# A change to a kernel

A Trainium2 kernel in raw Bass. Each change is traced through the code before it is run; then its result is given, and at the end why.

## The inputs

From the reference program:

~~~python
kernel_name = 'mk_vit_tower_d2_tok_img256_r4_e4b103'
~~~

The reference program's inputs, by name, type and shape:

~~~text
x: float32 [4, 3, 224, 224]
L0_tok_ln1_g: float32 [192]
L0_tok_ln1_b: float32 [192]
L0_tok_W1: float32 [192, 64]
L0_tok_b1: float32 [64]
L0_tok_ln2_g: float32 [64]
L0_tok_ln2_b: float32 [64]
L0_tok_Wp1: float32 [64, 64]
L0_tok_bp1: float32 [64]
L0_tok_lnp_g: float32 [64]
L0_tok_lnp_b: float32 [64]
L0_tok_Wp2: float32 [64, 64]
L0_tok_bp2: float32 [64]
L0_attn_wq: float32 [64, 64]
L0_attn_wk: float32 [64, 64]
L0_attn_wv: float32 [64, 64]
L0_attn_wa: float32 [64, 128]
L0_attn_wg: float32 [64, 64]
L0_attn_wo: float32 [64, 64]
L0_attn_gn_weight: float32 [64]
L0_attn_gn_bias: float32 [64]
L0_attn_bias: float32 [64]
L0_ffn_sW1: float32 [64, 64]
L0_ffn_sb1: float32 [64]
L0_ffn_sW2: float32 [64, 128]
L0_ffn_sb2: float32 [128]
L0_ffn_sW3: float32 [128, 64]
L0_ffn_sb3: float32 [64]
L0_ffn_eW1: float32 [4, 64, 128]
L0_ffn_eb1: float32 [4, 128]
L0_ffn_eW2: float32 [4, 128, 64]
L0_ffn_eb2: float32 [4, 64]
L0_ffn_eW3: float32 [4, 64, 64]
L0_ffn_eb3: float32 [4, 64]
L0_ffn_gW: float32 [64, 4]
L0_ffn_gb: float32 [4]
L1_attn_Q: float32 [8, 32, 64]
L1_attn_K: float32 [8, 32, 64]
L1_attn_VO: float32 [8, 64, 64]
L1_ffn_router_w: float32 [8, 64]
L1_ffn_w1: float32 [8, 64, 64]
L1_ffn_b1: float32 [8, 64]
L1_ffn_w2: float32 [8, 64, 64]
L1_ffn_b2: float32 [8, 64]
~~~

## The kernel

This version passes the check below. Parts that the changes do not touch are left out, as marked.

~~~python
from contextlib import ExitStack
import numpy as np
import concourse.bass as bass
from concourse import mybir
from concourse.alu_op_type import AluOpType as ALU
F32 = mybir.dt.float32
F32R = mybir.dt.float32r
ACT = mybir.ActivationFunctionType
AX = mybir.AxisListType
B, C, IMG, PS = 4, 3, 224, 8
NP = IMG // PS
TOK = NP * NP
HALF = TOK // 2
HCOL = NP // 2
D = 64
FEAT = C * PS * PS
KF = FEAT // 2
REP = 3
EPS = 1e-5
T = 112
NT = TOK // T
HEADS, R = 8, 32
HG = 4
NH = B * HEADS
TURN = 1
LEAD = 15
E0, E1 = 4, 8
# ... lines 28 to 33 stand in the diff
class Tally:
    def __init__(self, start=0):
        self.n, self.reg = start, 0
    def one(self):
        self.n += 1
        return 1
    def now(self):
        return self.reg + self.n
    def next(self):
        return self.reg + self.n + 1
def repeat(engine, start, stop, per, body):
    before = {t: t.n for t in per}
    with engine.Fori(start, stop) as i:
        for t, k in per.items():
            t.reg = (i - start) * k if start else i * k
        body(i)
        for t, k in per.items():
            assert t.n - before[t] == k, (t.n - before[t], k)
    for t, k in per.items():
        t.n, t.reg = before[t] + k * (stop - start), 0
TABLE_A = [("ident", 128), ("w1", 2 * D), ("ln1_g", 2), ("ln1_b", 2), ("b1", 1),
# ... lines 55 to 58 left out
           ("qk", 2 * 2 * 2 * 128), ("vo", HEADS * D), ("fold", D), ("e63", 1),
# ... lines 60 to 62 left out
TABLE_B = [("ident", 128), ("center", 128), ("mean", 128), ("router", 2 * E1), ("mw1", PAIRS * 128),
           ("mw2", PAIRS * D), ("mb2", 128), ("sel1", E1 * 128), ("idx1", E1), ("mb1", PAIRS)]
def columns(table):
    at, out = 0, {}
    for name, n in table:
        out[name] = (at, at + n)
        at += n
    return out, at
COLS_A, WIDTH_A = columns(TABLE_A)
EARLY_A = COLS_A["wp1"][0]
COLS_B, WIDTH_B = columns(TABLE_B)
def build(nc, x, table_a, table_b, out):
    ctx = ExitStack()
    with ctx:
        def sem(name):
            return ctx.enter_context(nc.semaphore(name))
        def sb(stack, name, shape, dt=F32):
            return stack.enter_context(nc.sbuf_tensor(name, shape, dt))
        wb = sb(ctx, "wb", [128, WIDTH_B])
        H = sb(ctx, "H", [128, B, HALF])
        xhat = sb(ctx, "xhat", [128, B, HALF])
        eps = sb(ctx, "eps", [128, 1])
        VB = sb(ctx, "VB", [128, HEADS, 2 * D + 2])
        XV = sb(ctx, "XV", [T, B, NT, D])
        reg1 = ExitStack()
        state = sb(reg1, "state", [128, B, HALF])
        act = sb(reg1, "act", [128, B, HALF])
# ... lines 90 to 102 left out
        xhl0 = sb(reg1, "xhl0", [128, B, 2, HALF], F32R)
        xs0 = sb(reg1, "xs0", [128, B, TOK], F32R)
        ew1r = sb(reg1, "ew1r", [128, 2, E0, 128], F32R)
        h1 = sb(reg1, "h1", [128, E0, 2, HALF])
        h2 = sb(reg1, "h2", [128, E0 // 2, 2, HALF])
        s1 = sb(reg1, "s1", [128, HALF])
        s2 = sb(reg1, "s2", [128, 2, HALF])
        gate0 = Gate(lambda n, shape, dt=F32: sb(reg1, n, shape, dt), E0)
        wT0 = sb(reg1, "wT0", [96, HALF], F32R)
        reg1.close()
        reg1 = ExitStack()
        QKH = sb(reg1, "QKH", [128, 2, B * 2, TOK], F32R)
        QKL = sb(reg1, "QKL", [128, 2, B * 2, TOK], F32R)
        reg2 = ExitStack()
        wa = sb(reg2, "wa", [128, WIDTH_A])
        XF = sb(reg2, "XF", [D, B, TOK])
        sq = sb(reg2, "sq", [128, B, HALF])
        rs = sb(reg2, "rs", [128, B, HALF])
        reg2.close()
        reg2 = ExitStack()
# ... lines 123 to 137 stand in the diff
        reg1.close()
        reg1 = ExitStack()
        sqm = sb(reg1, "sqm", [128, B, HALF])
        rsm = sb(reg1, "rsm", [128, B, HALF])
        wT1 = sb(reg1, "wT1", [96, B, HALF], F32R)
        mb2r = sb(reg1, "mb2r", [96, 2, 128], F32R)
        sel1r = sb(reg1, "sel1r", [96, PAIRS, 2, 128], F32R)
        mw1r = sb(reg1, "mw1r", [128, 2, PAIRS, 128], F32R)
        gate1 = Gate(lambda n, shape, dt=F32: sb(reg1, n, shape, dt), E1)
        xhl1 = sb(reg1, "xhl1", [128, B, 2, HALF], F32R)
        xs1 = sb(reg1, "xs1", [128, B, TOK], F32R)
        g1 = sb(reg1, "g1", [128, B, PAIRS, 2, HALF])
        Y = sb(reg1, "Y", [128, B, HALF])
# ... lines 151 to 153 left out
        P = ctx.enter_context(nc.psum_tensor("P", [128, 8, 512], F32))
        def bank(n, w=HALF):
            return P[:, n, 0:w]
        def A(name, rows=128):
            lo, hi = COLS_A[name]
            return wa[0:rows, lo:hi]
        def Bt(name, rows=128):
            lo, hi = COLS_B[name]
            return wb[0:rows, lo:hi]
        def col(name, n=0, rows=128):
            lo = COLS_A[name][0] + n
            return wa[0:rows, lo:lo + 1]
# ... lines 166 to 169 left out
        TOK2, POOL3, GATE, MOE0, ATT, MOE1 = range(6)
        pixels_in, wa_in, wb_in = sem("pixels_in"), sem("wa_in"), sem("wb_in")
        xf_in = [sem(f"xf_in{b}") for b in range(B)]
        vec_step, act_step = sem("vec_step"), sem("act_step")
# ... lines 174 to 180 left out
        centred, squared, var_full, rstd_ready, normed = (sem("centred"), sem("squared"), sem("var_full"),
                                                          sem("rstd_ready"), sem("normed"))
        main_full, t1_ready, silu_ready, h0_ready = sem("main_full"), sem("t1_ready"), sem("silu_ready"), sem("h0_ready")
        h_ready = sem("h_ready")
        logits_full, expo_in, expo_out, gates_ready = (sem("logits_full"), sem("expo_in"), sem("expo_out"),
# ... lines 186 to 188 left out
        qk_full, qk_hi, qk_lo = sem("qk_full"), sem("qk_hi"), sem("qk_lo")
# ... lines 190 to 194 left out
        max_full, max_done, mhl_ready = sem("max_full"), sem("max_done"), sem("mhl_ready")
        turn_full, turn_done = sem("turn_full"), sem("turn_done")
        st_full, exp_done, av_done, ctx_done = sem("st_full"), sem("exp_done"), sem("av_done"), sem("ctx_done")
        proj_full, proj_done = sem("proj_full"), sem("proj_done")
# ... lines 199 to 202 left out
        OUT_PARTS = ((0, 4), (4, OC))
# ... lines 204 to 237 left out
        def _(sync):
# ... lines 239 to 244 left out
            def stack_parts(split, xhl, xs, done):
                for b in range(B):
                    sync.wait_ge(split, b + 1)
                    for h in range(2):
                        for part in range(2):
                            sync.dma_start(xs[part * D:(part + 1) * D, b, h * HALF:(h + 1) * HALF].bitcast(F32),
                                           xhl[h * D:(h + 1) * D, b, part, :].bitcast(F32)).then_inc(done[b], 16)
            stack_parts(split0, xhl0, xs0, xs0_in)
            for b in range(B):
                sync.wait_ge(normed, 4 * ATT + b + 1)
                for h in range(2):
                    sync.dma_start(XF[:, b, h * HALF:(h + 1) * HALF],
                                   xhat[h * D:(h + 1) * D, b, :]).then_inc(xf_in[b], 16)
            def fill_stacks(i, s):
                rows = slice(s * R, (s + 1) * R)
# ... lines 260 to 264 left out
            def fill_values(b, group, s):
                sync.dma_start(XVs[:, s, :], XV[:, b, :, :].rearrange("p t d -> p (t d)")).then_inc(value_in[s], 16)
                sync.dma_start(VBs[:, s, :], VB[:, group * 4 + s, :]).then_inc(value_in[s], 16)
# ... lines 268 to 273 left out
            sync.wait_ge(qk_lo, 8)
# ... lines 275 to 282 left out
            def heads(i, b, group):
                for s in range(4):
# ... lines 285 to 289 left out
                    sync.wait_ge(proj_full, 4 * i + s + 1)
# ... lines 291 to 300 left out
            rows = out.rearrange("b (k i h j cd) d -> b i k h j (cd d)", k=REP, i=NP, h=2, j=OJ)
            for b in range(B):
                sync.wait_ge(hid_done, HID["out", b, 1] + 1)
                for j in range(OJ):
                    for k in range(REP):
                        sync.dma_start(rows[b, :, k, :, j, :], OT[j * NP:(j + 1) * NP, b, :, :]).then_inc(stored[b], 16)
# ... lines 307 to 309 left out
        def _(scalar):
            scalar.dma_start(wa[:, 0:EARLY_A], table_a[:, 0:EARLY_A]).then_inc(wa_in, 16)
            steps = Tally()
# ... lines 313 to 320 left out
            def tokens_out(g, p):
                scalar.wait_ge(patch_full, g + 1)
                nc.scalar.activation(
                    state.rearrange("p b (j i) -> p b j i", i=NP)[:, :, bass.ds(2 * g, 2), :].rearrange("p b j i -> p j b i"),
                    P[:, 4 + p, 0:2 * T].rearrange("p (j b i) -> p j b i", j=2, b=B), ACT.Identity,
# ... lines 326 to 338 left out
            repeat(scalar, 0, 2, {}, two)
# ... lines 340 to 343 left out
            def norm(S):
                for b in range(2):
                    scalar.wait_ge(centred, 4 * S + b + 1)
                    nc.scalar.activation(square_buf(S)[:, b, :], bank(b), ACT.Square).then_inc(squared, 1)
                for b in range(B):
                    scalar.wait_ge(var_full, 4 * S + b + 1)
                    nc.scalar.activation(rstd_buf(S)[:, b, :], bank(4 + b), ACT.Ln, bias=eps[:, :]).then_inc(act_step, steps.one())
                for b in range(B):
                    scalar.wait_ge(act_step, steps.now() - (B - 1 - b))
                    nc.scalar.activation(rstd_buf(S)[:, b, :], rstd_buf(S)[:, b, :], ACT.Exp, scale=-0.5).then_inc(rstd_ready, 1)
            norm(TOK2)
            for b in range(B):
                scalar.wait_ge(main_full, b + 1)
                nc.scalar.activation(state[:, b, :], bank(b), ACT.Identity, bias=col("bp1")).then_inc(t1_ready, 1)
            norm(POOL3)
            for b in range(B):
                scalar.wait_ge(normed, 4 * POOL3 + b + 1)
                nc.scalar.activation(act[:, b, :], xhat[:, b, :], ACT.Silu, bias=col("lnp_b"), scale=col("lnp_g"))\
                  .then_inc(silu_ready, 1)
            for b in range(B):
                scalar.wait_ge(main_full, B + b + 1)
                nc.scalar.activation(H[:, b, :], bank(b), ACT.Identity, bias=col("bp2")).then_inc(h0_ready, 1)
            norm(GATE)
            for b in range(B):
                scalar.wait_ge(main_full, 2 * B + b + 1)
                nc.scalar.activation(act[:, b, :], bank(b), ACT.Silu).then_inc(silu_ready, 1)
            norm(MOE0)
            def high_parts(S, xhl):
                for b in range(B):
                    scalar.wait_ge(normed, 4 * S + b + 1)
                    nc.scalar.activation(xhl[:, b, 0, :], xhat[:, b, :], ACT.Copy).then_inc(high_done, 1)
            high_parts(MOE0, xhl0)
            def exponents(gate, n):
                src, dst = (gate.dif, gate.ex) if n == 0 else (gate.d21, gate.e21)
                nc.scalar.activation(dst, src, ACT.Exp).then_inc(expo_out, 1)
            def hidden(key, dst, func, bias=None, rows=128, width=HALF):
                k = HID[key]
                scalar.wait_ge(hid_full, k + 1)
                nc.scalar.activation(dst, P[0:rows, ring(k)[0], 0:width], func, **({} if bias is None else dict(bias=bias)))\
                  .then_inc(hid_done, 1)
            for b in range(B + 1):
                if b >= 1:
# ... lines 386 to 399 stand in the diff
                    if b == 0:
                        scalar.wait_ge(expo_in, 1)
                        exponents(gate0, 0)
                    for e in range(E0):
                        for h in range(2):
                            hidden(("l1", b, e, h), h1[:, e, h, :], ACT.Relu, col("eb1", e))
            norm(ATT)
            for b in range(B):
# ... lines 408 to 417 stand in the diff
                scalar.wait_ge(st_full, k + 1)
                if not first:
                    scalar.wait_ge(av_done, k - 1)
                nc.scalar.activation(PT[:, p, :].rearrange("p (c n) -> p c n", c=2), P[0:T, 2 + 2 * p:4 + 2 * p, 0:HALF],
                                     ACT.Exp, scale=float(D) ** -0.5).then_inc(exp_done, 1)
            def context_out(n, first):
# ... lines 424 to 430 stand in the diff
                        n, step = 4 * i + s, 7 * s + u
                        exp_tile(7 * n + u, step % 2, first and step < 2)
                        if u == 0 and not (first and s == 0):
                            context_out(n - 1, first and s == 1)
            four_heads(0, True)
            repeat(scalar, 1, 8, {}, four_heads)
            context_out(NH - 1, False)
            norm(MOE1)
            high_parts(MOE1, xhl1)
            scalar.wait_ge(expo_in, 3)
            exponents(gate1, 0)
            def rows_out_of(b, part):
                c0, c1 = OUT_PARTS[part]
                k = HID["out", b, part]
                scalar.wait_ge(hid_full, k + 1)
                nc.scalar.activation(OT[:, b, :, :].rearrange("p h (c d) -> p h c d", d=D)[:, :, c0:c1, :],
                                     P[0:OJ * NP, ring(k)[0], 0:(c1 - c0) * 128].rearrange("p (c h d) -> p h c d", h=2, d=D),
                                     ACT.Copy).then_inc(hid_done, 1)
            def gelus(b):
                for p in range(PAIRS):
                    for h in range(2):
                        hidden(("g1", b, p, h), g1[:, b, p, h, :], ACT.Gelu, Bt("mb1")[:, p:p + 1])
            for b in range(3):
                gelus(b)
            for b in range(B):
                hidden(("wT1", b), wT1[:, b, :], ACT.Copy, rows=96)
            gelus(3)
            for b in range(B):
                for part in range(2):
                    rows_out_of(b, part)
        @block.gpsimd
        def _(pool):
            def heads(i):
                for s in (1, 2):
                    pool.wait_ge(proj_done, 4 * i + s + 1)
                    if s == 2:
                        pool.wait_ge(sums, 2 * i + 1)
                    nc.gpsimd.tensor_tensor(acc[:, s - 1, :], acc[:, 0, :] if s == 2 else part[:, 0, :],
                                                  part[:, s, :], ALU.add).then_inc(sums, 1)
            heads(0)
            repeat(pool, 1, 2 * B, {}, heads)
        @block.tensor
        def _(pe):
            def mm(dst, lhsT, rhs, start=True, stop=True, **more):
                return nc.tensor.matmul(dst, lhsT, rhs, start=start, stop=stop, **more)
            pe.wait_ge(wa_in, 16)
            def turn(g, p):
                pe.wait_ge(xn_ready, g + 1)
                for q in range(4):
                    for k in range(2):
                        last = nc.tensor.transpose(P[0:KF, 2 * p + k, q * T:(q + 1) * T], xn[:, p, q, k * KF:(k + 1) * KF],
                                                   A("ident", T)[:, 0:T])
                last.then_inc(turned, 1)
            def project(g, p):
                pe.wait_ge(xT_ready, 2 * g + 2)
                w1 = A("w1", KF).rearrange("p (k d) -> p k d", k=2)
                for k in range(2):
                    for h in range(2):
                        last = mm(P[h * D:(h + 1) * D, 4 + p, 0:2 * T], w1[:, k, :], xT[:, p, k, 2 * T * h:2 * T * (h + 1)],
                                  k == 0, k == 1)
                last.then_inc(patch_full, 1)
# ... lines 492 to 499 left out
            def norm(S, src, source, count):
                for b in range(B):
                    pe.wait_ge(source, count(b))
                    mm(bank(b), Bt("center"), src[:, b, :]).then_inc(centred, 1)
                for b in range(B):
# ... lines 505 to 508 left out
                    mm(bank(4 + b), Bt("mean"), square_buf(S)[:, b, :]).then_inc(var_full, 1)
            pe.wait_ge(wb_in, 32)
            for h in range(2):
                last = mm(P[h * D:(h + 1) * D, 7, 0:HEADS * D], A("fold", D), A("vo", D))
            last.then_inc(vo_full, 1)
            pe.wait_ge(vb_ready, 1)
            norm(TOK2, state, t0_done, lambda b: GROUPS)
            for b in range(B):
                pe.wait_ge(normed, 4 * TOK2 + b + 1)
                mm(bank(b), A("wp1"), xhat[:, b, :]).then_inc(main_full, 1)
            norm(POOL3, state, t1_ready, lambda b: b + 1)
            for b in range(B):
                pe.wait_ge(silu_ready, b + 1)
                mm(bank(b), A("wp2"), act[:, b, :]).then_inc(main_full, 1)
            norm(GATE, H, h0_ready, lambda b: b + 1)
            for b in range(B):
                pe.wait_ge(normed, 4 * GATE + b + 1)
                mm(bank(b), A("wg"), xhat[:, b, :]).then_inc(main_full, 1)
            pe.wait_ge(woy_ready, 1)
            for b in range(B):
                pe.wait_ge(silu_ready, B + b + 1)
                mm(bank(4 + b), woy[:, :], act[:, b, :]).then_inc(main_full, 1)
            norm(MOE0, H, h_ready, lambda b: b + 1)
            def logits(weights, E, S):
                for b in range(B):
                    pe.wait_ge(normed, 4 * S + b + 1)
                    if b == 0:
                        pe.wait_ge(rstd_ready, 4 * S + 1)
                    for ct in range(NGT):
                        at = (b * NGT + ct) * 2 * E
                        last = mm(P[0:GT, 4, at:at + 2 * E], xhat[:, b, ct * GT:(ct + 1) * GT], weights)
                last.then_inc(logits_full, 1)
# ... lines 541 to 546 left out
            def gate_rows(key, wsp, b, first):
                n = bank_of(key, first)
                for ct in range(NGT):
                    last = nc.tensor.transpose(P[0:96, n, ct * GT:(ct + 1) * GT], wsp[:, b * NGT + ct, :].bitcast(F32),
                                               Bt("ident", GT)[:, 0:GT])
                last.then_inc(hid_full, 1)
# ... lines 553 to 555 left out
            def first_layer(b):
                mm(bank(bank_of(("s1", b), 0)), A("sw1"), xhat[:, b, :]).then_inc(hid_full, 1)
# ... lines 558 to 560 left out
                for e in range(E0):
                    for h in range(2):
                        n = bank_of(("l1", b, e, h), 0)
                        for part in range(2):
                            last = mm(bank(n), ew1r[:, part, e, :], xs0[:, b, h * HALF:(h + 1) * HALF], part == 0, part == 1)
                        last.then_inc(hid_full, 1)
            def broadcast_gate(sel, rows, n):
                first, banks = wbc_banks(n)
                if n >= first + len(banks):
                    pe.wait_ge(wbc_done, n - len(banks) + 1)
                mm(bank(banks[(n - first) % len(banks)]), sel, rows).then_inc(wbc_full, 1)
            logits(A("gw"), E0, MOE0)
            first_layer(0)
            for b in range(B):
                for p in range(E0 // 2):
                    pe.wait_ge(hid_done, HID["l1", b, 2 * p + 1, 1] + 1)
                    for h in range(2):
                        n = bank_of(("l2", b, p, h), 0)
                        for e in range(2):
                            last = mm(P[e * D:(e + 1) * D, n, 0:HALF], ew2[:, 2 * p + e, :], h1[:, 2 * p + e, h, :])
                        last.then_inc(hid_full, 1)
                pe.wait_ge(hid_done, HID["s1", b] + 1)
                for h in range(2):
                    mm(bank(bank_of(("s2", b, h), 0)), sw2[:, h, :], s1[:, :]).then_inc(hid_full, 1)
                if b == 0:
                    pe.wait_ge(gates_ready, 1)
                gate_rows(("wT", b), gate0.wsp, b, 0)
# ... lines 588 to 594 left out
                if b >= 1:
                    pe.wait_ge(h_ready, B + b)
                for part in range(2):
                    mm(bank(7), eb3r[:, part, :], wT0[:, :], part == 0, False, skip_group_check=True)
                for h in range(2):
                    mm(P[h * D:(h + 1) * D, 7, 0:HALF], A("sw3"), s2[:, h, :], False, False, skip_group_check=True)
                for m in range(E0):
                    if m + 2 < E0:
                        broadcast_gate(sel0r[:, 1, m, :], wT0[:, :], E0 * b + m + 2)
                    pe.wait_ge(wbc_done, E0 * b + m + 1)
                    h = m % 2
                    last = mm(P[h * D:(h + 1) * D, 7, 0:HALF], ew3[:, m // 2, :], h2[:, m // 2, h, :], False,
                              m // 2 == E0 // 2 - 1, skip_group_check=True)
                last.then_inc(moe_full, 1)
            norm(ATT, H, h_ready, lambda b: B + b + 1)
            qk = A("qk").rearrange("p (q g h n) -> p q g h n", q=2, g=2, h=2)
            for b in range(B):
                pe.wait_ge(normed, 4 * ATT + b + 1)
# ... lines 613 to 624 stand in the diff
            pe.wait_ge(qk_lo, 8 * B)
            def max_tile(i, s, t, c, first=False):
                if t == 0 and c == 0:
                    pe.wait_ge(slot_in[s], 96 * (i + 1))
                if not first:
                    pe.wait_ge(max_done, 14 * (4 * i + s) + 2 * t + c - 1)
                mm(P[0:T, c, 0:HALF], Qs[0:96, s, t * T:(t + 1) * T], Ks[0:96, s, c * HALF:(c + 1) * HALF]).then_inc(max_full, 1)
            def max_turn(i, s):
                pe.wait_ge(mhl_ready, 4 * i + s + 1)
                nc.tensor.transpose(P[0:2 * NT, 7, 0:T], mhl[:, :].bitcast(F32), Bt("ident", T)[:, 0:T]).then_inc(turn_full, 1)
            def score_tile(i, s, u, p, first):
                k = 7 * (4 * i + s) + u
                if u == 0:
                    pe.wait_ge(mrow_in[s], 16 * (i + 1))
                if not first:
                    pe.wait_ge(exp_done, k - 1)
                for c in range(2):
                    last = mm(P[0:T, 2 + 2 * p + c, 0:HALF], Ks[:, s, u * T:(u + 1) * T], Qs[:, s, c * HALF:(c + 1) * HALF])
                last.then_inc(st_full, 1)
            def context_tile(i, s, u, p, first):
                n = 4 * i + s
                if u == 0:
                    pe.wait_ge(value_in[s], 32 * (i + 1))
# ... lines 648 to 668 stand in the diff
                        step = 7 * s + u
                        ahead = step + LEAD
# ... lines 671 to 676 stand in the diff
                            if not (first and s < 2):
                                pe.wait_ge(proj_done, 4 * i + s - 1)
                            max_turn(i + (s == 3), (s + 1) % 4)
                        if not (first and step == 0):
                            before = step - 1
# ... lines 682 to 689 stand in the diff
                    max_turn(0, 0)
                for c in range(2):
                    max_tile(0, j // 7, j % 7, c, j == 0)
            four_heads(0, first=True)
# ... lines 694 to 710 stand in the diff
            def turn_out(b, part):
                if part == 0:
                    pe.wait_ge(h_ready, 3 * B + b + 1)
                n = bank_of(("out", b, part), HID1)
                c0, c1 = OUT_PARTS[part]
                for c in range(c0, c1):
                    w = OJ * NP
                    last = nc.tensor.transpose(P[0:w, n, (c - c0) * 128:(c - c0 + 1) * 128], Y[:, b, c * w:(c + 1) * w], Bt("ident"))
                last.then_inc(hid_full, 1)
            def hidden_layer(b):
                pe.wait_ge(xs1_in[b], 64)
                for p in range(PAIRS):
                    for h in range(2):
                        n = bank_of(("g1", b, p, h), HID1)
                        for part in range(2):
                            last = mm(bank(n), mw1r[:, part, p, :], xs1[:, b, h * HALF:(h + 1) * HALF], part == 0, part == 1)
                        last.then_inc(hid_full, 1)
# ... lines 728 to 733 left out
            mw2 = Bt("mw2").rearrange("p (e n) -> p e n", e=PAIRS)
# ... lines 735 to 743 left out
            for b in range(B):
                sums = MOE1_BANKS[b % 2]
                if b >= 2:
                    pe.wait_ge(h_ready, 3 * B + b - 1)
                for part in range(2):
                    mm(bank(sums), mb2r[:, part, :], wT1[:, b, :], part == 0, False, skip_group_check=True)
                for e in range(2 * PAIRS):
# ... lines 751 to 755 left out
                    last = mm(P[h * D:(h + 1) * D, sums, 0:HALF], mw2[:, e // 2, :], g1[:, b, e // 2, h, :], False,
                              e // 2 == PAIRS - 1, skip_group_check=True)
                last.then_inc(moe_full, 1)
                if b == 0:
                    hidden_layer(3)
            for part in range(2):
                turn_out(B - 1, part)
        @block.vector
        def _(vector):
            steps = Tally()
            def own():
                vector.wait_ge(vec_step, steps.now())
            nc.vector.memset(eps[:, :], EPS).then_inc(eps_set, 1)
            nc.vector.memset(VB[:, :, :], 0.0).then_inc(vec_step, steps.one())
            nc.vector.memset(XV[:, :, :, :], 1.0)
            def pixels(g, q):
                return X.rearrange("p c r w -> p (c r) w")[:, :, bass.ds((q // 2 * HCOL + 2 * g + q % 2) * PS, PS)]
            def stats(g, p):
                for q in range(4):
                    nc.vector.bn_stats(bst[:, p, q, :], pixels(g, q)).then_inc(vec_step, steps.one())
            def moments(g, p):
                for q in range(4):
                    last = nc.vector.bn_aggr(mv[:, p, q, :], bst[:, p, q, :])
                last.then_inc(stats_ready, 1)
            def apply(g, p):
                vector.wait_ge(sd_ready, g + 1)
                nc.vector.reciprocal(ri[:, p, :], sd[:, p, :]).then_inc(vec_step, steps.one())
                own()
                for q in range(4):
                    last = nc.vector.tensor_scalar(xn[:, p, q, :].rearrange("p (r w) -> p r w", w=PS), pixels(g, q),
                                                   mv[:, p, q, 0:1], ri[:, p, q:q + 1], ALU.subtract, ALU.mult)
                last.then_inc(xn_ready, 1)
# ... lines 788 to 806 left out
            for h in range(2):
                part_ = slice(h * D, (h + 1) * D)
                at = h * (D + 1)
                nc.vector.tensor_copy(VB[part_, :, at:at + D], P[part_, 7, 0:HEADS * D].rearrange("p (e d) -> p e d", d=D))
                last = nc.vector.tensor_copy(VB[part_, :, at + D], wa[part_, COLS_A["e63"][0]:COLS_A["e63"][1]].broadcast_to([D, HEADS]))
            last.then_inc(vb_ready, 1)
            nc.vector.tensor_scalar(ycol[:, :], col("gn_w"), 0.0, col("gn_b"), ALU.mult, ALU.add).then_inc(vec_step, steps.one())
            own()
            nc.vector.tensor_scalar(woy[:, :], A("wo"), ycol[:, :], None, ALU.mult).then_inc(woy_ready, 1)
            nc.vector.tensor_copy(sel0r[:, :, :, :], A("sel0", 96).rearrange("p (e h n) -> p e h n", e=E0 // 2, h=2)).then_inc(sel0_ready, 1)
            nc.vector.memset(gate0.wsp[:, :, :].bitcast(F32), 0.0).then_inc(vec_step, steps.one())
            def split_weights(hi, lo, w):
                nc.vector.tensor_copy(hi, w).then_inc(vec_step, steps.one())
# ... lines 820 to 823 left out
            def norm(S, xhl=None, split=None, between=None):
                for b in range(2, B):
                    vector.wait_ge(centred, 4 * S + b + 1)
                    nc.vector.tensor_copy(xhat[:, b, :], bank(b)).then_inc(vec_step, steps.one())
# ... lines 828 to 836 left out
                for b in range(B):
                    vector.wait_ge(rstd_ready, 4 * S + b + 1)
                    ins = nc.vector.tensor_tensor(xhat[:, b, :], bank(b), rstd_buf(S)[:, b, :], ALU.mult)
                    if S == TOK2:
                        ins.then_inc(vec_step, steps.one())
                        own()
                        ins = nc.vector.tensor_scalar(xhat[:, b, :], xhat[:, b, :], col("ln2_g"), col("ln2_b"), ALU.mult, ALU.add)
                    ins.then_inc(normed, 1)
# ... lines 845 to 851 left out
            for b in range(B):
                vector.wait_ge(main_full, 3 * B + b + 1)
                nc.vector.scalar_tensor_tensor(H[:, b, :], bank(4 + b), col("abias"), H[:, b, :], ALU.add, ALU.add)\
                  .then_inc(h_ready, 1)
            norm(MOE0, xhl0, split0)
            def tt(o, a, b_, op):
                nc.vector.tensor_tensor(o, a, b_, op).then_inc(vec_step, steps.one())
                own()
            def reduce(o, a, op):
                nc.vector.tensor_reduce(o, a, AX.X, op).then_inc(vec_step, steps.one())
                own()
            def gating(gate, E, bias, idx, pair_softmax, asked):
                N = B * NGT * 2
                wide = [GT, N, E]
                def over(r):
                    return r.unsqueeze(2).broadcast_to(wide)
                vector.wait_ge(logits_full, asked["logits"])
                lg = P[0:GT, 4, 0:N * E].rearrange("p (n e) -> p n e", e=E)
                if bias is not None:
                    tt(gate.a[:, :, :], lg, bias.unsqueeze(1).broadcast_to(wide), ALU.add)
                    lg = gate.a[:, :, :]
                reduce(gate.m[:, :], lg, ALU.max)
                nc.vector.tensor_tensor(gate.dif, lg, over(gate.m[:, :]), ALU.subtract).then_inc(expo_in, 1)
                vector.wait_ge(expo_out, asked["exp"])
                reduce(gate.m[:, :], gate.ex, ALU.add)
                nc.vector.reciprocal(gate.m[:, :], gate.m[:, :]).then_inc(vec_step, steps.one())
                own()
                tt(gate.p[:, :, :], gate.ex, over(gate.m[:, :]), ALU.mult)
# ... lines 880 to 882 left out
                for r, s in zip(best, chosen):
                    reduce(r, probs, ALU.max)
                    tt(s, probs, over(r), ALU.is_equal)
                    tt(s, s, idx.unsqueeze(1).broadcast_to(wide), ALU.mult)
                    reduce(gate.m[:, :], s, ALU.max)
                    tt(s, s, over(gate.m[:, :]), ALU.is_equal)
                    if r is best[0]:
                        nc.vector.scalar_tensor_tensor(gate.a[:, :, :], s, -2.0, probs, ALU.mult, ALU.add)\
                          .then_inc(vec_step, steps.one())
                        own()
                        probs = gate.a[:, :, :]
                if pair_softmax:
                    nc.vector.tensor_tensor(gate.d21, gate.v2[:, :], gate.v1[:, :], ALU.subtract).then_inc(expo_in, 1)
                    vector.wait_ge(expo_out, asked["exp"] + 1)
                    nc.vector.tensor_scalar(gate.m[:, :], gate.e21, 1.0, None, ALU.add).then_inc(vec_step, steps.one())
                    own()
                    nc.vector.reciprocal(gate.v1[:, :], gate.m[:, :]).then_inc(vec_step, steps.one())
                    own()
                    tt(gate.v2[:, :], gate.e21, gate.v1[:, :], ALU.mult)
                else:
                    tt(gate.m[:, :], gate.v1[:, :], gate.v2[:, :], ALU.add)
                    nc.vector.tensor_scalar(gate.m[:, :], gate.m[:, :], 1e-12, None, ALU.max).then_inc(vec_step, steps.one())
                    own()
                    nc.vector.reciprocal(gate.m[:, :], gate.m[:, :]).then_inc(vec_step, steps.one())
                    own()
                    tt(gate.v1[:, :], gate.v1[:, :], gate.m[:, :], ALU.mult)
                    tt(gate.v2[:, :], gate.v2[:, :], gate.m[:, :], ALU.mult)
                tt(gate.s1[:, :, :], gate.s1[:, :, :], over(gate.v1[:, :]), ALU.mult)
                tt(gate.s2[:, :, :], gate.s2[:, :, :], over(gate.v2[:, :]), ALU.mult)
                tt(gate.p[:, :, :], gate.s1[:, :, :], gate.s2[:, :, :], ALU.add)
                w = gate.p.rearrange("p (n h) e -> p n (h e)", h=2)
                hi, lo = gate.wsp[:, :, 0:2 * E], gate.wsp[:, :, 32:32 + 2 * E]
                nc.vector.tensor_copy(hi, w).then_inc(vec_step, steps.one())
                own()
                nc.vector.tensor_tensor(lo, w, hi.bitcast(F32), ALU.subtract).then_inc(gates_ready, 1)
            gating(gate0, E0, A("gb", GT)[:, 0:E0], A("idx0", GT), True, {"logits": 1, "exp": 1})
            def times_gate(n, buf):
                vector.wait_ge(wbc_full, n + 1)
                first, banks = wbc_banks(n)
                nc.vector.tensor_tensor(buf, bank(banks[(n - first) % len(banks)]), buf, ALU.mult).then_inc(wbc_done, 1)
            for b in range(B):
                for e in range(E0):
                    times_gate(E0 * b + e, h2[:, e // 2, e % 2, :])
                vector.wait_ge(moe_full, b + 1)
                nc.vector.scalar_tensor_tensor(H[:, b, :], bank(7), col("sb3"), H[:, b, :], ALU.add, ALU.add)\
                  .then_inc(h_ready, 1)
            norm(ATT)
            for n in range(8 * B):
# ... lines 931 to 939 stand in the diff
                nc.vector.tensor_reduce(mx[:, c, t:t + 1], bank(c)[0:T, :], AX.X, ALU.max).then_inc(max_done, 1)
            def minus_max(i, s):
                vector.wait_ge(max_done, 14 * (4 * i + s) + 14)
                nc.vector.tensor_tensor(mxf[:, :], mx[:, 0, :], mx[:, 1, :], ALU.max).then_inc(vec_step, steps.one())
                own()
                nc.vector.tensor_scalar(mhl[:, 0:NT], mxf[:, :], -1.0, None, ALU.mult).then_inc(vec_step, steps.one())
                own()
                nc.vector.scalar_tensor_tensor(mhl[:, NT:2 * NT], mxf[:, :], -1.0, mhl[:, 0:NT].bitcast(F32),
                                               ALU.mult, ALU.subtract).then_inc(mhl_ready, 1)
            def max_rows(i, s):
                vector.wait_ge(turn_full, 4 * i + s + 1)
                nc.vector.tensor_copy(mT[:, :], P[0:2 * NT, 7, 0:T]).then_inc(turn_done, 1)
# ... lines 952 to 965 stand in the diff
                nc.vector.tensor_tensor(OUT[:, i, :], acc[:, 1, :], part[:, 0, :], ALU.add).then_inc(grouped, 1)
            def image_sum(b):
                vector.wait_ge(grouped, 2 * b + 2)
                nc.vector.tensor_tensor(OUT[:, 2 * b, :], OUT[:, 2 * b, :], OUT[:, 2 * b + 1, :], ALU.add).then_inc(summed, 1)
            def four_heads(i, first=False, final=False):
                for s in range(4):
                    for u in range(NT):
# ... lines 973 to 984 stand in the diff
                            image_sum(s)
                        if more:
                            row_max(*tile, 1)
                            if ahead % 7 == 6:
                                minus_max(i + ahead // 28, ahead // 7 % 4)
            for j in range(LEAD):
                if j in (7, 14):
                    minus_max(0, j // 7 - 1)
                if j == 8:
                    max_rows(0, 0)
# ... lines 995 to 1008 stand in the diff
                split_weights(mb2r[:, 0, :], mb2r[:, 1, :], Bt("mb2", 96))
                split_weights(mw1r[:, 0, :, :], mw1r[:, 1, :, :], Bt("mw1").rearrange("p (e n) -> p e n", e=PAIRS))\
                  .then_inc(w1_split, 1)
                nc.vector.memset(gate1.wsp[:, :, :].bitcast(F32), 0.0).then_inc(vec_step, steps.one())
            norm(MOE1, xhl1, split1, operands)
            own()
            gating(gate1, E1, None, Bt("idx1", GT), False, {"logits": 2, "exp": 3})
            def block_sum(b):
                vector.wait_ge(moe_full, B + b + 1)
                tt(xhat[:, b, :], bank(MOE1_BANKS[b % 2]), xhat[:, b, :], ALU.add)
                def view(tile, order):
                    return tile[:, b, :].rearrange(order, c=OC, j=OJ)
                nc.vector.tensor_tensor(view(Y, "p (c j i) -> p c j i"), view(xhat, "p (j c i) -> p c j i"),
                                        view(H, "p (j c i) -> p c j i"), ALU.add).then_inc(h_ready, 1)
# ... lines 1023 to 1030 left out
class Gate:
    def __init__(self, tile, E):
        N = B * NGT * 2
        wide = {n: tile(f"gate{E}_{n}", [GT, N, E]) for n in ("a", "dif", "ex", "p", "s1", "s2")}
        flat = {n: tile(f"gate{E}_{n}", [GT, N]) for n in ("m", "v1", "v2", "d21", "e21")}
# ... lines 1036 to 1039 left out
        self.wsp = tile(f"gate{E}_wsp", [GT, B * NGT, 96], F32R)
def kernel(**inputs):
# ... lines 1042 to 1048 left out
    def table(cols, width, blocks):
        t = np.zeros((128, width), np.float32)
        for name, value in blocks.items():
            lo, hi = cols[name]
            t[0:value.shape[0], lo:hi] = value.reshape(value.shape[0], hi - lo)
# ... lines 1054 to 1079 left out
    def gate_biases(v):
        E = v.shape[0]
# ... lines 1082 to 1093 left out
    qk = np.stack([np.stack([side(w[4 * g:4 * g + 4].reshape(4 * R, D).T) for g in range(2)], 1)
# ... lines 1095 to 1123 left out
~~~

## The check

Each version is built for the chip and then run in the instruction-level simulator with its race detector on. The run must end, and the outputs must be finite and agree with the reference within bounds. A version can fail by a data race, a semaphore race, a deadlock, NaN or inf, wrong values, a read of memory that it has not written, or a refusal by the build. The simulator fills memory that was never written with NaN and refuses most reads of bytes that still belong to an earlier tile.

## Change 1, to the kernel above

~~~diff
--- before.py
+++ after.py
@@ -28,6 +28,7 @@
 PAIRS = E1 // 2
 GT = 98
 NGT = HALF // GT
+NQ = 2 * NGT
 HROWS = 98
 OJ, OC = 2, HCOL // 2
 GROUPS = 7
@@ -123,15 +124,15 @@
         XVs = sb(reg2, "XVs", [T, 4, NT * D])
         VBs = sb(reg2, "VBs", [128, 4, 2 * D + 2])
         PT = sb(reg2, "PT", [T, 2, TOK])
-        CT = sb(reg2, "CT", [128, 4 * T])
+        CT = sb(reg2, "CT", [128, HALF])
         mx = sb(reg2, "mx", [T, 2, NT])
         mxf = sb(reg2, "mxf", [T, NT])
         mhl = sb(reg2, "mhl", [T, 2 * NT], F32R)
         mT = sb(reg2, "mT", [2 * NT, T], F32R)
-        zi = sb(reg2, "zi", [T, NT])
-        part = sb(reg2, "part", [T, 3, NT * D])
-        acc = sb(reg2, "acc", [T, 2, NT * D])
-        OUT = sb(reg2, "OUT", [T, 2 * B, NT * D])
+        zi = sb(reg2, "zi", [GT, NQ])
+        part = sb(reg2, "part", [GT, 3, NQ * D])
+        acc = sb(reg2, "acc", [GT, 2, NQ * D])
+        OUT = sb(reg2, "OUT", [GT, 2 * B, NQ * D])
         Qs = sb(reg2, "Qs", [HROWS, 4, TOK], F32R)
         Ks = sb(reg2, "Ks", [HROWS, 4, TOK], F32R)
         reg2.close()
@@ -386,14 +387,14 @@
                     c = b - 1
                     if c >= 1:
                         scalar.wait_ge(moe_full, c)
+                    if c == 0:
+                        scalar.wait_ge(expo_in, 2)
+                        exponents(gate0, 1)
                     for p in range(E0 // 2):
                         for h in range(2):
                             hidden(("l2", c, p, h), h2[:, p, h, :], ACT.Relu, col("eb2", p))
                     for h in range(2):
                         hidden(("s2", c, h), s2[:, h, :], ACT.Relu, col("sb2"))
-                    if c == 0:
-                        scalar.wait_ge(expo_in, 2)
-                        exponents(gate0, 1)
                     hidden(("wT", c), wT0[:, :], ACT.Copy, rows=96)
                 if b < B:
                     hidden(("s1", b), s1[:, :], ACT.Relu, col("sb1"))
@@ -408,10 +409,10 @@
                 for k in range(8):
                     qk, group, h = k // 4, k // 2 % 2, k % 2
                     scalar.wait_ge(qk_full, 8 * b + k + 1)
-                    nc.scalar.activation(QKH[:, qk, 2 * b + group, h * HALF:(h + 1) * HALF], bank(k % 4), ACT.Copy)\
+                    nc.scalar.activation(QKH[:, qk, 2 * b + group, h * HALF:(h + 1) * HALF], bank(4 + k % 4), ACT.Copy)\
                       .then_inc(qk_hi, 1)
                 scalar.wait_ge(xv_full, b + 1)
-                nc.scalar.activation(XV[:, b, :, 0:D - 1], P[0:T, 4 + b, 0:NT * D].rearrange("p (t d) -> p t d", d=D)[:, :, 0:D - 1],
+                nc.scalar.activation(XV[:, b, :, 0:D - 1], P[0:T, b, 0:NT * D].rearrange("p (t d) -> p t d", d=D)[:, :, 0:D - 1],
                                      ACT.Copy).then_inc(xv_done, 1)
             scalar.wait_ge(slots_set, 1)
             def exp_tile(k, p, first):
@@ -424,7 +425,7 @@
                 scalar.wait_ge(av_done, 7 * n + 7)
                 if not first:
                     scalar.wait_ge(proj_full, n)
-                nc.scalar.activation(CT[:, :], P[:, 6, 0:4 * T], ACT.Copy).then_inc(ctx_done, 1)
+                nc.scalar.activation(CT[:, :], bank(6), ACT.Copy).then_inc(ctx_done, 1)
             def four_heads(i, first=False):
                 for s in range(4):
                     for u in range(NT):
@@ -613,12 +614,10 @@
                 for k in range(8):
                     if 8 * b + k >= 4:
                         pe.wait_ge(qk_lo, 8 * b + k - 3)
-                    elif b == 0:
-                        pe.wait_ge(normed, 4 * ATT + B)
-                    mm(bank(k % 4), qk[:, k // 4, k // 2 % 2, k % 2, :], xhat[:, b, :]).then_inc(qk_full, 1)
+                    mm(bank(4 + k % 4), qk[:, k // 4, k // 2 % 2, k % 2, :], xhat[:, b, :]).then_inc(qk_full, 1)
                 pe.wait_ge(xf_in[b], 32)
                 for t in range(NT):
-                    last = nc.tensor.transpose(P[0:T, 4 + b, t * D:(t + 1) * D], XF[:, b, t * T:(t + 1) * T],
+                    last = nc.tensor.transpose(P[0:T, b, t * D:(t + 1) * D], XF[:, b, t * T:(t + 1) * T],
                                                A("ident", D)[:, 0:D])
                 last.then_inc(xv_full, 1)
             pe.wait_ge(xv_done, B)
@@ -648,21 +647,25 @@
                     if not first:
                         pe.wait_ge(ctx_done, n)
                 pe.wait_ge(exp_done, 7 * n + u + 1)
-                tiles = PT[:, p, :].rearrange("p (t c) -> p t c", c=T)
-                xv = XVs[:, s, u * D:(u + 1) * D]
-                mm(P[0:D, 6, 0:4 * T], xv, tiles[:, 0:7:2, :], u == 0, u == NT - 1)
-                mm(P[D:128, 6, 0:3 * T], xv, tiles[:, 1:6:2, :], u == 0, u == NT - 1).then_inc(av_done, 1)
-            def head_out(i, s, first):
+                for h in range(2):
+                    last = mm(P[h * D:(h + 1) * D, 6, 0:HALF], XVs[:, s, u * D:(u + 1) * D], PT[:, p, h * HALF:(h + 1) * HALF],
+                              u == 0, u == NT - 1, skip_group_check=True)
+                last.then_inc(av_done, 1)
+            def head_out(i, s, first, bank1_used):
                 n = 4 * i + s
                 pe.wait_ge(ctx_done, n + 1)
                 if not first:
                     pe.wait_ge(proj_done, n)
                 if not (isinstance(n, int) and n > NH - 3):
                     pe.wait_ge(turn_done, n + 3)
-                for k in range(4):
-                    w = 2 * D + 2 if k < 3 else D + 1
-                    last = mm(P[0:T, 7, k * 130:k * 130 + w], CT[:, k * T:(k + 1) * T], VBs[:, s, 0:w])
-                last.then_inc(proj_full, 1)
+                W = D + 1
+                for k in range(NGT):
+                    tokens = CT[:, k * GT:(k + 1) * GT]
+                    if k < NGT - 1:
+                        mm(P[0:GT, 7, 2 * k * W:2 * (k + 1) * W], tokens, VBs[:, s, :])
+                mm(P[0:GT, 7, 6 * W:7 * W], tokens, VBs[:, s, 0:W])
+                pe.wait_ge(max_done, bank1_used)
+                mm(P[0:GT, 1, HALF:HALF + W], tokens, VBs[:, s, W:2 * W]).then_inc(proj_full, 1)
             def four_heads(i, first=False, final=False):
                 for s in range(4):
                     for u in range(NT):
@@ -671,6 +674,10 @@
                         more = not (final and ahead >= 28)
                         tile = (i + ahead // 28, ahead // 7 % 4, ahead % 7)
                         score_tile(i, s, u, step % 2, first and step < 2)
+                        if more and u == 4:
+                            if not (first and s == 0):
+                                pe.wait_ge(proj_done, 4 * i + s)
+                            max_tile(i + (ahead - 1) // 28, (ahead - 1) // 7 % 4, (ahead - 1) % 7, 1)
                         if more:
                             max_tile(*tile, 0)
                         if u == TURN and not (final and s == 3):
@@ -682,8 +689,9 @@
                             context_tile(i if before >= 0 else i - 1, before // 7 % 4, before % 7, before % 2,
                                          first and before < 7)
                         if u == 2 and not (first and s == 0):
-                            head_out(i if s else i - 1, (s - 1) % 4, first and s == 1)
-                        if more:
+                            used = 14 * (4 * tile[0] + tile[1]) + 2 * tile[2] if more else 14 * NH
+                            head_out(i if s else i - 1, (s - 1) % 4, first and s == 1, used)
+                        if more and u != 3:
                             max_tile(*tile, 1)
             for j in range(LEAD):
                 if j == 8:
@@ -694,17 +702,13 @@
             repeat(pe, 1, 7, {}, four_heads)
             four_heads(7, final=True)
             context_tile(7, 3, 6, 1, False)
-            head_out(7, 3, False)
-            ident = Bt("ident", T)
+            head_out(7, 3, False, 14 * NH)
             for b in range(B):
                 pe.wait_ge(summed, b + 1)
-                for t in range(NT):
-                    lo, hi = t * T, (t + 1) * T
-                    rows = OUT[:, 2 * b, t * D:(t + 1) * D]
+                for k in range(NGT):
                     for h in range(2):
-                        c0, c1 = max(lo, h * HALF), min(hi, (h + 1) * HALF)
-                        if c1 > c0:
-                            last = mm(P[h * D:(h + 1) * D, b, c0 - h * HALF:c1 - h * HALF], rows, ident[:, c0 - lo:c1 - lo])
+                        last = mm(P[h * D:(h + 1) * D, 2 + b, k * GT:(k + 1) * GT], OUT[:, 2 * b, (2 * k + h) * D:(2 * k + h + 1) * D],
+                                  Bt("ident", GT)[:, 0:GT])
                 last.then_inc(join_full, 1)
             norm(MOE1, H, h_ready, lambda b: 2 * B + b + 1)
             logits(Bt("router"), E1, MOE1)
@@ -931,9 +935,8 @@
                 b, k = n // 8, n % 8
                 cols = (slice(None), k // 4, 2 * b + k // 2 % 2, slice(k % 2 * HALF, (k % 2 + 1) * HALF))
                 vector.wait_ge(qk_hi, n + 1)
-                nc.vector.tensor_tensor(QKL[cols], bank(k % 4), QKH[cols].bitcast(F32), ALU.subtract).then_inc(qk_lo, 1)
+                nc.vector.tensor_tensor(QKL[cols], bank(4 + k % 4), QKH[cols].bitcast(F32), ALU.subtract).then_inc(qk_lo, 1)
             vector.wait_ge(xv_done, B)
-            nc.vector.memset(P[D:128, 6, 3 * T:4 * T], 0.0)
             nc.vector.memset(Ks[96:98, :, :].bitcast(F32), 1.0).then_inc(slots_set, 1)
             def row_max(i, s, t, c):
                 vector.wait_ge(max_full, 14 * (4 * i + s) + 2 * t + c + 1)
@@ -952,14 +955,18 @@
             def divide(i, s):
                 n = 4 * i + s
                 vector.wait_ge(proj_full, n + 1)
-                got = P[0:T, 7, 0:NT * (D + 1)].rearrange("p (t d) -> p t d", d=D + 1)
-                nc.vector.reciprocal(zi[:, :], got[:, :, D]).then_inc(vec_step, steps.one())
+                blocks = ((slice(0, NQ - 1), P[0:GT, 7, 0:(NQ - 1) * (D + 1)].rearrange("p (t d) -> p t d", d=D + 1)),
+                          (slice(NQ - 1, NQ), P[0:GT, 1, HALF:HALF + D + 1].unsqueeze(1)))
+                for at, got in blocks:
+                    nc.vector.reciprocal(zi[:, at], got[:, :, D]).then_inc(vec_step, steps.one())
                 own()
-                over = zi[:, :].unsqueeze(2).broadcast_to([T, NT, D])
                 if s == 3:
                     vector.wait_ge(sums, 2 * i + 1)
-                nc.vector.tensor_tensor(part[:, s % 3, :].rearrange("p (t d) -> p t d", d=D), got[:, :, 0:D], over,
-                                        ALU.mult).then_inc(proj_done, 1)
+                for at, got in blocks:
+                    n = at.stop - at.start
+                    last = nc.vector.tensor_tensor(part[:, s % 3, at.start * D:at.stop * D].rearrange("p (t d) -> p t d", d=D),
+                                                   got[:, :, 0:D], zi[:, at].unsqueeze(2).broadcast_to([GT, n, D]), ALU.mult)
+                last.then_inc(proj_done, 1)
             def group_sum(i):
                 vector.wait_ge(sums, 2 * i + 2)
                 vector.wait_ge(proj_done, 4 * i + 4)
@@ -973,12 +980,12 @@
                         ahead = 7 * s + u + LEAD
                         more = not (final and ahead >= 28)
                         tile = (i + ahead // 28, ahead // 7 % 4, ahead % 7)
+                        if u == 3 and not (first and s == 0):
+                            divide(i if s else i - 1, (s - 1) % 4)
                         if more:
                             row_max(*tile, 0)
                         if u == TURN and not (final and s == 3):
                             max_rows(i + (s == 3), (s + 1) % 4)
-                        if u == 3 and not (first and s == 0):
-                            divide(i if s else i - 1, (s - 1) % 4)
                         if u == 4 and s == 0 and not first:
                             group_sum(i - 1)
                         if u == 5 and s < B - 1 and final:
@@ -995,14 +1002,14 @@
                 for c in range(2):
                     row_max(0, j // 7, j % 7, c)
             four_heads(0, first=True)
-            repeat(vector, 1, 7, {steps: 4 * 3}, four_heads)
+            repeat(vector, 1, 7, {steps: 4 * 4}, four_heads)
             four_heads(7, final=True)
             divide(7, 3)
             group_sum(7)
             image_sum(B - 1)
             for b in range(B):
                 vector.wait_ge(join_full, b + 1)
-                nc.vector.tensor_tensor(H[:, b, :], bank(b), H[:, b, :], ALU.add).then_inc(h_ready, 1)
+                nc.vector.tensor_tensor(H[:, b, :], bank(2 + b), H[:, b, :], ALU.add).then_inc(h_ready, 1)
             def operands():
                 nc.vector.tensor_copy(sel1r[:, :, :, :], Bt("sel1", 96).rearrange("p (e h n) -> p e h n", e=PAIRS, h=2))\
                   .then_inc(sel1_ready, 1)
~~~

### Trace

1. The diff in order.
- `NQ = 8`. CT becomes [128,392]; zi, part, acc and OUT get 98 rows and 8 blocks.
- ScalarE: `exponents(gate0, 1)` moves ahead of the "l2" and "s2" work.
- QK results move to banks 4..7 and XV transposes to bank b. The wait on all of ATT `normed` is removed.
- `context_out` copies `bank(6)`. `context_tile` writes two halves of 392 columns.
- `head_out` writes seven 65-column blocks in bank 7 and the eighth in bank 1, columns 392:457. `max_tile(...,1)` of u=3 moves to u=4.
- The join goes to banks 2+b.
- VectorE: bank 4+k%4 for QKL, bank 6 memset removed, `divide` in two pieces and earlier, steps 4*4, H read from bank 2+b.

2. Space. From the printed tiles, ctx takes wb 9328 + H 6272 + xhat 6272 + eps 4 + VB 4160 + XV 7168 = 33204 B. QKH and QKL add 100352, giving 133556. The second reg2 is 7168+2080+6272+1568+56+28+56+448+32+6144+4096+16384+12544+12544 = 69420. The sum is 202976 against about 212992 usable, so about 10 KB remain. Qs and Ks move up by about 3100 B. Could an early slot fill now hit wa or XF, which lie at the start of the same region? They move away from those tiles, so the shift adds no overlap there.

3. Exponents. ScalarE at b=1, c=0 waits `expo_in` 2. VectorE reaches it from `expo_out` 1, which ScalarE posts at b=0, and from its own steps. `gating` waits on no `hid_done`. The order of `hidden` calls is unchanged. No cycle.

4. QK banks. For b=0 PE waits only `normed >= 4*ATT+1`, then writes banks 4,5,6,7. Those held the variances, read by the four Ln activations. Could Ln 3 still read bank 7? `normed` 1 needs `rstd_ready` 1, posted by Exp 0, which is issued after all four Ln. Exp 0 formally waits only for Ln 0 (`steps.now() - 3`), but the Trainium skill's TensorE page gives the ScalarE queue as strict FIFO, so Exp 0 completing puts Ln 1..3 behind it. This is the tightest order in the hunk. VectorE meanwhile reads banks 0..3, which QK no longer touches. At k=4, `qk_lo >= 1` frees bank 4; at b=1, k=0, `qk_lo >= 5` covers n=4, the last user of bank 4; at b=3, k=7, `qk_lo >= 28` covers n=27 in bank 7.

5. The removed wait also let QKH be written only after all images were normed. QKH overlays state, act, h1 and others. ScalarE writes it after its own `norm(ATT)`; PE's expert reads ended before `moe_full` and `h_ready`. VectorE's remaining norm work uses PSUM, rs and xhat, which are elsewhere. The wait is not needed there.

6. XV. Bank b, columns 0:448, is written after `normed` b+1 and `xf_in[b] >= 32`. The last reader of bank b is the multiply that posts that `normed`. ScalarE reads the bank under `xv_full`. Max tiles and scores start after `xv_done >= 4` and `qk_lo >= 32`.

7. Context. Head n has u=0..6; half h writes partitions 64h..64h+63, columns 0:392, start at u=0. Does the second start clear the first half's bits? The Trainium skill's PSUM page clears per bank and written quadrants; the halves use quadrants 0,1 and 2,3. All 128x392 entries are written, so the removed memset leaves nothing unwritten under `bank(6)`.

8. Values. VBs maps rows 0:64 to columns 0:65 and rows 64:128 to 65:130. CT block k gives half 0 then half 1, so block 2k+h. k=0..2 fill 0:390; k=3 gives 390:455 in bank 7 and columns 65:130 of VBs to bank 1. `divide` reads 7 blocks of 65 and then [98,1,65]; part receives blocks 0..6 and 7. The join sends block 2k+h to partitions 64h, columns 98k, matching token h*392+98k+j of H. Shapes are [98,64] by [98,98].

9. Bank 1 before the write. At i=0, s=1, u=2, `ahead` is 24, tile (0,3,3), used = 14*3+6 = 48. Tiles 0..47 are reduced, including (3,2,1) in bank 1. In a loop trip the same formula holds with i. For the final group s=2, `ahead` is 31, so used = 448, all reductions. VectorE posts tile 47 at u=1, before it needs this head's `proj_full`.

10. Bank 1 after the write. At u=2 PE issues max tile (t,1) over columns 0:392; its start clears bits, not the data at 392:457. VectorE reduces it after `max_full`, columns 0:392 only, then divides at u=3. PE at u=3 issues only c=0 in bank 0. At u=4 it waits `proj_done >= 4i+s`, exactly the head just divided, before the deferred tile. Hence PE never writes bank 1 during the read.

11. Could that wait lock? VectorE at u=3 divides first, then reduces c=0, then waits for the c=1 which PE issues at u=4. PE's score at u=4 needs an earlier exp, whose needs are earlier contexts. `divide` for s=3 needs `sums` 2i+1, supplied after two earlier `proj_done`. Final group: u=3 and u=4 both have `more` for s=0,1 (18/19, 25/26) and neither for s=2 (32/33). First group, s=0: no wait and no divide. Nothing closes a cycle or drops a tile.

12. Counts. Each head makes two steps in `minus_max` and two reciprocals, 4*4 = 16 per trip, which meets the assertion. `proj_done` rides the second multiply; DVE completes in order, and `own()` follows both reciprocals. `proj_full` rides the last matmul, and matmuls complete in program order, so CT is free at that count. Bank 7 still has `turn_done >= n+3` and `proj_done >= n`.

13. Join banks 2..5 were last read by the exps, all before `ctx_done` 32, awaited in the last `head_out`. Norm MOE1 writes bank 2 after `h_ready` 2B+3, later than image 0's read of bank 2; bank 3 likewise after image 1's. Banks 0 and 1 are done after the last divide.

14. No fault is found. The riskiest new accesses are the early QK writes of banks 5..7, closed by FIFO order behind `rstd_ready`, and the shared bank 1, closed by `pe.wait_ge(proj_done, 4 * i + s)`. The forecast is a pass, with slight doubt on how the detector treats step 4.

Verdict before the run: it passes the check (chance of passing: 85 in 100).

### Result

The version passed the check.

## Why change 1 passed

A near version failed with a data race:

~~~text
PsumBankConflict: PSUM bank conflict (core 0): DVE READ(P) and the earlier PE WRITE(P) both use PSUM bank 1, partitions 0-31, and nothing orders them: the earlier instruction is PE instruction #1937 and engine DVE is only synchronized with PE instructions through #1926.
Prior Instruction I-3327 :  PE Matmult out=[dt.float32@P_set+610:[[4096, 64], [1, 98]]] in=[dt.float32@wb_set:[[2332, 98], [1, 98]], dt.float32@OUT_set+1152:[[4096, 98], [1, 64]]] start_tensor_calc=True stop_tensor_calc=True tile_size=(128, 64) tile_position=(0, 0) 
Current Instruction I-4870 : DVE Reciprocal out=[dt.float32@zi_set+7:[[8, 98], [1, 1]]] in=[dt.float32@P_set+968:[[4096, 98], [1, 1]]]  update:S[vec_step]++1
~~~

From that version to this one:

~~~diff
--- before.py
+++ after.py
@@ -708,5 +708,5 @@
                 for k in range(NGT):
                     for h in range(2):
-                        last = mm(P[h * D:(h + 1) * D, b, k * GT:(k + 1) * GT], OUT[:, 2 * b, (2 * k + h) * D:(2 * k + h + 1) * D],
+                        last = mm(P[h * D:(h + 1) * D, 2 + b, k * GT:(k + 1) * GT], OUT[:, 2 * b, (2 * k + h) * D:(2 * k + h + 1) * D],
                                   Bt("ident", GT)[:, 0:GT])
                 last.then_inc(join_full, 1)
@@ -1010,5 +1010,5 @@
             for b in range(B):
                 vector.wait_ge(join_full, b + 1)
-                nc.vector.tensor_tensor(H[:, b, :], bank(b), H[:, b, :], ALU.add).then_inc(h_ready, 1)
+                nc.vector.tensor_tensor(H[:, b, :], bank(2 + b), H[:, b, :], ALU.add).then_inc(h_ready, 1)
             def operands():
                 nc.vector.tensor_copy(sel1r[:, :, :, :], Bt("sel1", 96).rearrange("p (e h n) -> p e h n", e=PAIRS, h=2))\
~~~

The easiest place to break is the tail, where the join starts while `divide(7, 3)` may still read bank 1. `head_out` puts the eighth block in `P[0:GT, 1, HALF:HALF + W]`. PE then waits only `summed >= b + 1`. In the final group VectorE runs `image_sum(s)` at u == 5 for s = 0, 1, 2, so `summed` can be 3 before the last divide. For b = 1 it orders nothing against that divide.

The near version wrote image b's join to bank b. The message fits: PE's write at 610 = 512 + 98 is bank 1, k = 1, h = 0, with OUT at 1152 = 1024 + 128, so b = 1. The Reciprocal reads 968 = 512 + 392 + 64, the divisor column of the eighth block, into `zi` 7. DVE is synchronized through #1926, likely the last `proj_full` matmul; #1937 is the eleventh join matmul after it. The rule, from the message: two engines in one bank and partition group must be ordered, even on disjoint columns.

`P[h * D:(h + 1) * D, 2 + b, ...]` uses banks 2 to 5. Their last readers are the exps. The final `context_tile(7, 3, 6, 1, False)` waits `exp_done >= 224`, before the join. Image 3 also waits `summed` 4, after the divide. H reads `bank(2 + b)`. Norm MOE1 rewrites bank 1 only after `h_ready`, posted after `divide(7, 3)`.

The trace in hindsight. The forecast was right. Step 13 decided the tail: it placed the join in banks 2..5 and found the exps finished before it. It did not say that `summed` 2 is posted before `divide(7, 3)`, which is why bank 1 would not do for image 1. Bank 0 is not at fault: `divide` does not read it, and the last `head_out` has waited for all 448 reductions. Steps 9 and 10 closed bank 1 inside the head loop by `max_done` and `proj_done`. The result settles for the checker the doubt left in step 14 about the early QK writes of step 4; it settles nothing about the chip. Steps 3 and 5 rest partly on left-out lines of `gating` and `norm`.

To carry over. When a result block moves into a PSUM bank that later code also writes, check the last trip: whether the semaphore that releases the later writer is posted after the last read of that bank, or already before it.
